# A change to a kernel

A Trainium2 kernel in raw Bass. Each change is traced through the code before it is run; then its result is given, and at the end why.

## The kernel

This version passes the check below. Parts that the changes do not touch are left out, as marked.

~~~python
from contextlib import ExitStack
import concourse.bass as bass
from concourse import mybir
F32 = mybir.dt.float32
F32R = mybir.dt.float32r
BF16 = mybir.dt.bfloat16
I32 = mybir.dt.int32
ALU = mybir.AluOpType
ACT = mybir.ActivationFunctionType
AX = mybir.AxisListType
P = 128
BANK = 512
# ... lines 13 to 15 left out
        self.engine, self.passed = engine, {}
    def wait_ge(self, *events):
        for sem, value in zip(events[::2], events[1::2]):
            if value > self.passed.get(id(sem), 0):
                self.passed[id(sem)] = value
                self.engine.wait_ge(sem, value)
class Sems:
    def __init__(self, nc, ctx):
        self.nc, self.ctx, self.back, self.n = nc, ctx, [], 0
    def take(self):
        if self.back:
            return self.back.pop(0)
        self.n += 1
        return self.ctx.enter_context(self.nc.semaphore(f"s{self.n}")), 0
# ... lines 30 to 32 left out
class Signal:
    def __init__(self, phase, *shape):
        self.sem, self.first = phase.sems.take()
        self.shape, self.made = shape, 0
        phase.signals.append(self)
    def at(self, *index):
        n = 0
        assert len(index) == len(self.shape)
        for size, i in zip(self.shape, index):
            assert 0 <= i < size
            n = n * size + i
        return self.sem, self.first + n + 1
    def up(self, *index):
        assert self.at(*index)[1] == self.first + self.made + 1, (index, self.made)
        self.made += 1
        return self.sem, 1
    def ends(self):
        return [(self.sem, self.first + self.made)]
# ... lines 51 to 54 left out
    def at(self, name):
        return super().at(self.names.index(name))
    def up(self, name):
        assert self.names[self.made] == name, (name, self.made)
        self.made += 1
        return self.sem, 1
class Loads:
    def __init__(self, phase, slots, each=1):
# ... lines 63 to 65 left out
    def at(self, n):
        sem, first = self.slots[n % len(self.slots)]
        return sem, first + 16 * self.each * (n // len(self.slots) + 1)
    def up(self, n):
        k = n % len(self.slots)
        assert self.made[k] // self.each == n // len(self.slots)
        self.made[k] += 1
        return self.slots[k][0], 16
# ... lines 74 to 78 left out
class Banks:
    def __init__(self, psum, first, n):
        self.psum, self.first, self.n, self.next = psum, first, n, 0
        self.free, self.of = {}, {}
    def take(self, *key, width=1):
        self.next = -(-self.next // width) * width
        k = self.first + self.next % self.n
        self.next += width
        self.of[key] = k
        return k
    def freed(self, k):
        return self.free.get(k, (None, 0))
    def view(self, *key):
        return self.psum[:, self.of[key], :]
def f32(ap):
    return ap.bitcast(F32)
def products(pairs):
    out = []
    for (ah, al), (bh, bl) in pairs:
        out += [(al, bh), (ah, bl), (ah, bh)]
    return out
def xattn_block(nc, dims, ins, const, out):
    B, T, D, E, M, NH, I = (dims[k] for k in ("B", "T", "D", "E", "M", "NH", "I"))
    HD, CC = D // NH, E
    CHD = CC // NH
    DT, TT, ET, MT = D // P, T // P, E // P, M // P
    assert T == BANK and D == BANK and M == 2 * BANK and HD == 32 and CHD == 16
    GH = P // HD
# ... lines 107 to 110 left out
    pe, act, dve, pool, sp = queues = [Queue(e) for e in every_engine]
    def alloc(ctx, name, shape, dt=F32):
        return ctx.enter_context(nc.sbuf_tensor(name, shape, dt))
    def allocs(ctx, name, n, shape, dt=F32):
# ... lines 115 to 123 left out
    psum = top.enter_context(nc.psum_tensor("psum", [P, 8, BANK], F32))
    def gemm(o, passes):
        for i, (lhsT, rhs) in enumerate(passes):
            last = nc.tensor.matmul(o, lhsT, rhs, start=(i == 0), stop=(i == len(passes) - 1))
        return last
    def T_(ap_pair, *idx):
        return ap_pair[0][idx], ap_pair[1][idx]
    every = slice(None)
    def tile(i, n=P):
        return slice(i * n, (i + 1) * n)
    def subtract(o, a, b):
        return nc.vector.tensor_tensor(o, a, b, ALU.subtract)
    def scaled(o, src, norm, t, r):
        return nc.vector.scalar_tensor_tensor(out=o, in0=src, scalar=norm_ws[:, norm, t:t + 1], in1=r, op0=ALU.mult,
                                              op1=ALU.mult)
    hT = alloc(top, "hT", [P, B, DT, T])
# ... lines 140 to 144 left out
    norm_ws = alloc(top, "norm_ws", [P, 4, DT])
# ... lines 146 to 165 left out
    with ExitStack() as ph:
# ... lines 167 to 171 left out
        with ExitStack() as setup:
            phase = Phase(sems)
            staging = allocs(setup, "wstage", 4, [P, D])
# ... lines 175 to 203 left out
            def setup_sp():
# ... lines 205 to 221 left out
                cols = ins["mask_cols"].rearrange("p (b t) -> p b t", b=B)
# ... lines 223 to 294 left out
                v.tensor_copy(turn_r[:, :], turn_raw[:, :]).then_inc(*prep.up("turn"))
# ... lines 296 to 307 left out
        phase = Phase(sems)
# ... lines 309 to 320 left out
        rstd = alloc(ph, "n0_rstd", [P, T])
# ... lines 322 to 328 left out
        for n, use in enumerate(turns):
            if use[0] != "S":
                load_of[use] = sum(u[0] != "S" for u in turns[n % 2:n:2]) * 2 + n % 2
        x_hi, x_lo = Signal(phase, B, DT), Signal(phase, B, DT)
# ... lines 333 to 347 left out
        mean_made, rooted, rstd_made = Signal(phase, B - 1), Signal(phase, B - 1), Signal(phase, B - 1)
# ... lines 349 to 352 left out
        def l0_sp():
            def load(kind, b, j, view, src):
                n = turn_of[kind, b, j]
                if n >= 2:
                    sp.wait_ge(*read_at(n - 2))
                nc.sync.dma_start(view(mem_in[n % 2]), src).then_inc(*mem_loaded.up(load_of[kind, b, j]))
# ... lines 359 to 361 left out
                    load("T", b, j, lambda s: s[:, :], ins["ctxT"][b, tile(f), tile(half, T)])
# ... lines 363 to 367 left out
                    src = ins["ctx"][b].rearrange("(t p) e -> p t e", p=P)[:, tile(j, MT // 4), :]
# ... lines 369 to 472 left out
                    a.activation(memT[0][:, f, tile(half, T)], mem_in[turn_of["T", b, j] % 2][:, :], ACT.Copy).then_inc(
                        *memT_hi.up(b, j))
# ... lines 475 to 554 left out
                    subtract(memT[1][:, f, tile(half, T)], mem_in[turn_of["T", b, j] % 2][:, :],
                             f32(memT[0][:, f, tile(half, T)])).then_inc(*memT_lo.up(b, j))
# ... lines 557 to 595 left out
                            v.tensor_tensor(rstd[:, :], rstd[:, :], mem_in[turn_of["S", b - 1, t] % 2][:, :],
                                            ALU.add).then_inc(*square_added.up(b - 1, t - 1))
# ... lines 598 to 641 left out
    with ExitStack() as ph:
        phase = Phase(sems)
# ... lines 644 to 646 left out
        staging = allocs(ph, "qkv_stage", 2, [P, D])
        xs = [pair(ph, f"xn{i}", [P, DT, T]) for i in range(2)]
        tmp = allocs(ph, "xn_tmp", 2, [P, T])
        square = alloc(ph, "n1_sq", [P, T])
        rstd = alloc(ph, "n1_rstd", [P, T])
# ... lines 652 to 661 left out
        steps = {b: ([("sums", ("h", B - 1)), ("finish", ("h", B - 1))] if b == 0 else [])
# ... lines 663 to 674 left out
        mean_made, rooted, rstd_made = (Signal(phase, len(norms)) for _ in range(3))
        normed0_last = Signal(phase, DT)
        scaled_x, x_hi, x_lo = (Signal(phase, B, DT) for _ in range(3))
# ... lines 678 to 730 left out
        def qkv_act():
            a = nc.scalar
            def sums(norm):
# ... lines 734 to 753 left out
            def weight(n):
                w, _, t, part = weights[n]
# ... lines 756 to 801 left out
        def qkv_dve():
            v = nc.vector
            def sums(norm):
# ... lines 805 to 824 left out
            def weight(n):
                w, _, t, part = weights[n]
# ... lines 827 to 836 left out
                v.tensor_tensor(prod[:, :], banks.view("turn", b, i), sin[:, :], ALU.mult).then_inc(*by_sin.up(b, i))
# ... lines 838 to 898 left out
        def qkv_sp():
            def load(n):
                _, name, t, part = weights[n]
                if n >= 2:
                    sp.wait_ge(*w_lo.at(n - 2))
                nc.sync.dma_start(staging[n % 2][:, :], ins[name][tile(t), tile(part, D)]).then_inc(*stage_in.up(n))
# ... lines 905 to 933 left out
    with ExitStack() as ph:
        phase = Phase(sems)
        NEG = 3 * HD
        GROUPS, N = B * DT, B * DT * GH
        PAIRS = N // 2
# ... lines 939 to 946 left out
        sums = allocs(ph, "ssums", 2, [P, T])
        ctx = allocs(ph, "sctx", 2, [P, T])
        xs = pair(ph, "cx", [P, DT, T])
        xe = allocs(ph, "cxe", 2, [P, T])
        sets, accs, outs = Banks(psum, 0, 6), Banks(psum, 6, 1), Banks(psum, 7, 1)
# ... lines 952 to 962 left out
        dense_made, dense_l, dense_set, added = (Signal(phase, B, DT, 2), Signal(phase, B, DT), Signal(phase, B, DT),
# ... lines 964 to 967 left out
        def turned_groups(n):
            return [g for g in range(GROUPS) if n == max(0, 4 * g - 2)]
# ... lines 970 to 974 left out
        def closing(n, after):
            return [p // 2 for p in out_ended(n - after) if p % 2]
        def dense_piece(n):
            b, f = divmod(n - 24, GROUPS)
            return [(b, f)] if 0 <= b < B and f < DT else []
# ... lines 980 to 987 left out
        def self_pe():
# ... lines 989 to 1004 left out
            def values(p, part):
                (b, f), h = divmod(p // 2, DT), 2 * (p % 2)
                if part == 0:
                    k = accs.take("out", p)
                    pe.wait_ge(*accs.freed(k))
                    accs.free[k] = ctx_out.at(p) + sums_out.at(p)
                k = accs.of["out", p]
                pe.wait_ge(*exped.at(2 * p + 1))
                pe.wait_ge(*v_loaded.at(b))
                pe.wait_ge(*ones_set.at())
                for j in ((0, 3), (1, 2))[part]:
                    w = T - j * P
                    cols = slice(at_of[w], at_of[w] + w)
                    for i in range(4):
                        head = (f * GH + h + i % 2) * HD
                        o = nc.tensor.matmul(psum[tile(i, HD), k, j * P:T],
                                             v_in[b % 2][:, j, head:head + HD] if i < 2 else ones[:, :],
                                             probs[(2 * p + i % 2) % 5][:, cols], start=(j == 0), stop=(j == 2),
                                             skip_group_check=True)
                o.then_inc(*out_made.up(p, part))
            def dense(b, f):
# ... lines 1026 to 1104 left out
        def self_dve():
# ... lines 1106 to 1109 left out
            for n in range(STEPS):
# ... lines 1111 to 1150 left out
                for half in range(2):
                    for g in closing(n, half):
                        cols = tile(half, T // 2)
# ... lines 1154 to 1169 left out
        def self_sp():
            def load(g):
                b, f = divmod(g, DT)
                if g >= 3:
                    sp.wait_ge(*col_made.at(GH * (g - 3) + GH - 1))
                for tile_, part, order in ((q_in[g % 3], 0, (0, 1, 0)), (k_in[g % 3], 1, (0, 0, 1))):
                    for j, hl in enumerate(order):
                        nc.sync.dma_start(f32(tile_[j * HD:(j + 1) * HD, :, :]),
                                          self_qk[b, part, f, hl, :, :].rearrange("(h r) t -> r h t", h=GH)).then_inc(
                            *loaded.up(g))
# ... lines 1180 to 1211 left out
    with ExitStack() as ph:
        KR = 3 * CHD
        HP = P // 2
        PAIRS, PAR = 2, 2
        VW = 2 * CHD
        GROUPS = B * NH // 4
        U = PAIRS * MT
        N = GROUPS * U
        GPT = P // (4 * CHD)
        SLOTS = 3
# ... lines 1222 to 1224 left out
        v_rows = alloc(ph, "xv_rows", [P, MT, 4 * CHD])
# ... lines 1226 to 1239 left out
        with ExitStack() as mid:
            phase = Phase(sems)
            wcq = pair(mid, "wcq", [P, DT, CC])
            staging = allocs(mid, "cq_stage", 4, [P, CC])
            squares = allocs(mid, "n2_sq", 2, [P, T])
            rstd = allocs(mid, "n2_rstd", B, [P, T])
# ... lines 1246 to 1251 left out
            mean_made, rooted, rstd_made = Signal(phase, B), Signal(phase, B), Signal(phase, B)
            scaled_x, x_hi, x_lo = Signal(phase, B, DT), Signal(phase, B, DT), Signal(phase, B, DT)
# ... lines 1254 to 1309 left out
            def queries_dve():
# ... lines 1311 to 1314 left out
                def halves(b):
                    for t in range(DT):
# ... lines 1317 to 1319 left out
                        scaled(tmp[t][:, :], hT[:, b, t, :], 2, t, rstd[b][:, :]).then_inc(*scaled_x.up(b, t))
# ... lines 1321 to 1323 left out
                for b in range(B):
                    for t in range(1, DT):
# ... lines 1326 to 1328 left out
                        v.tensor_tensor(rstd[b][:, :], rstd[b][:, :], squares[(b * (DT - 1) + t - 1) % 2][:, :],
                                        ALU.add).then_inc(*square_added.up(b, t - 1))
                for t in range(DT):
                    dve.wait_ge(*w_hi.at(t))
                    subtract(wcq[1][:, t, :], staging[t][:, :], f32(wcq[0][:, t, :])).then_inc(*w_lo.up(t))
                for b in range(B):
                    dve.wait_ge(*rooted.at(b))
                    v.reciprocal(rstd[b][:, :], rstd[b][:, :]).then_inc(*rstd_made.up(b))
                halves(0)
                for b in range(B):
                    if b + 1 < B:
                        halves(b + 1)
                    for i in range(ET):
                        dve.wait_ge(*q_hi.at(b, i))
                        subtract(q_out[i % 2][1][:, :], banks.view("q", b, i), f32(q_out[i % 2][0][:, :])).then_inc(
# ... lines 1344 to 1349 left out
        phase = Phase(sems)
        phase.signals += phase0.signals
        wcd = pair(ph, "wcd", [P, ET, D])
        parts = allocs(ph, "xmax", 2, [P, PAR, U])
        peaks = allocs(ph, "xpeak", 2, [P, U])
        neg = [pair(ph, f"xneg{i}", [U, P]) for i in range(2)]
        raw = allocs(ph, "xraw", 2, [P, T])
        ctx = allocs(ph, "xctx", 2, [P, T])
        sums = allocs(ph, "xsums", 2, [P, T])
# ... lines 1359 to 1364 stand in the diff
        up_w = [tuple(k[:, :, :].rearrange("p a m -> p (a m)")[:, tile(half, UP)].rearrange("p (t i) -> p t i", i=P)
                      for half in range(2)) for k in k_in[1:] + k_in[:1]]
        down_w = [(q[:, 0, :], q[:, 1, :]) for q in q_in[1:] + q_in[:1]]
        values0 = v_in[0][:, :, :, :].rearrange("p a b c -> p (a b c)")
# ... lines 1369 to 1375 stand in the diff
        FULL = GROUPS // 2
        L_MLP, V_MLP = ("l_gate", "l_up", "l_down"), ("v_gate", "v_up", "v_down")
        wcd_in, wcd_hi, wcd_lo = Loads(phase, 2), Signal(phase, ET), Signal(phase, ET)
        loaded, v_loaded, neg_in = Loads(phase, SLOTS, each=12), Loads(phase, 1), Loads(phase, 2, each=4)
        row_made, maxed = Signal(phase, N), Signal(phase, N)
        topped, peaks_turned, neg_hi, neg_lo = (Signal(phase, GROUPS) for _ in range(4))
        col_made, exped, out_made = Signal(phase, N), Signal(phase, N), Signal(phase, N // PAIRS)
        spread = Signal(phase, GROUPS)
        raw_out, compacted = Signal(phase, GROUPS), Loads(phase, 2, each=8)
# ... lines 1385 to 1402 stand in the diff
                n, range(n + LEAD, min(n + LEAD + 1, N)))
# ... lines 1404 to 1410 stand in the diff
            return [m // U for m in value_unit(n) if m % U == U - 1]
# ... lines 1412 to 1424 stand in the diff
            return early_stage[i][j][:, :].rearrange("p (t i) -> p t i", i=P), [h[:, tile(j, DT), :] for h in up_w[i]]
        def rows_of(i):
            return min(P, I - i * P)
# ... lines 1428 to 1432 left out
        def load_part(names, i, j):
            n, cols = rows_of(i), slice(i * P, i * P + rows_of(i))
# ... lines 1435 to 1437 left out
        def cross_pe():
            def row(m):
# ... lines 1440 to 1442 left out
                k = sets.take("row", m, width=2)
                pe.wait_ge(*loaded.at(g))
                pe.wait_ge(*sets.freed(k))
                for par in range(PAR):
                    rows = slice(HP * par, HP * par + KR)
                    r = nc.tensor.matmul(psum[:, k + par, :], q_in[g % SLOTS][rows, pr, tile(i)],
                                         k_in[g % SLOTS][rows, pr, tile(half, BANK)], start=True, stop=True)
                r.then_inc(*row_made.up(m))
                sets.free[k] = maxed.at(m)
            def turn(g):
                k = outs.take("peaks", g)
                pe.wait_ge(*topped.at(g))
                pe.wait_ge(*outs.freed(k))
                nc.tensor.transpose(psum[0:U, k, 0:P], peaks[g % 2][:, :], ident[:, :]).then_inc(*peaks_turned.up(g))
                outs.free[k] = neg_lo.at(g)
            def values(m):
                g, u = divmod(m, U)
                t = u // PAIRS
                pe.wait_ge(*spread.at(g))
                pe.wait_ge(*v_ones.at(g % 2))
                if t == 0:
                    k = accs.take("out", g)
                    pe.wait_ge(*accs.freed(k))
                    accs.free[k] = raw_out.at(g)
                k = accs.of["out", g]
                pe.wait_ge(*exped.at(m))
                for h in range(PAIRS * PAR):
                    pr, par = divmod(h, PAR)
                    o = nc.tensor.matmul(psum[tile(h, 32), k, :], v_in[g % 2][:, t, h, :],
                                         probs[(m - 1 + pr) % 4][:, tile(par, T)], start=(t == 0), stop=(t == MT - 1),
                                         skip_group_check=True)
                o.then_inc(*out_made.up(m // PAIRS))
            first = {}
            first_passes = [products([(T_(up_w[0], every, part * DT + t, every), (normed(0, 0, t), normed(1, 0, t)))
                                      for t in range(DT)]) for part in range(2)]
            first_products = [(part, i) for part in range(2) for i in range(3 * DT)]
# ... lines 1479 to 1494 stand in the diff
                        pe.wait_ge(*early_lo.at(0, 1))
                    k = sets.take("col", n, width=2)
                    pe.wait_ge(*neg_in.at(g))
                    pe.wait_ge(*sets.freed(k))
                    for par in range(PAR):
                        rows = slice(HP * par, HP * par + KR + 2)
                        c = nc.tensor.matmul(psum[:, k + par, :], k_in[g % SLOTS][rows, pr, tile(t)],
                                             q_in[g % SLOTS][rows, pr, :], start=True, stop=True)
# ... lines 1503 to 1525 stand in the diff
                    for j in range(TT):
# ... lines 1527 to 1538 stand in the diff
                act.wait_ge(*wcd_in.at(i))
                a.activation(wcd[0][:, i, :], staging[i][:, :], ACT.Copy).then_inc(*wcd_hi.up(i))
            for n in range(-2, STEPS):
                if 0 <= n < N:
                    k = sets.of["col", n]
# ... lines 1544 to 1548 left out
                for g in ending(n):
                    act.wait_ge(*out_made.at(MT * g + MT - 1))
                    if g >= 2:
# ... lines 1552 to 1564 stand in the diff
                    stage, halves = early_part(i, j)
                    act.wait_ge(*early_in.at(3 * i + j))
                    act.wait_ge(*col_made.at(U * (GROUPS - 2 + i) - 1))
                    a.activation(halves[0], stage, ACT.Copy).then_inc(*early_hi.up(i, j))
# ... lines 1569 to 1571 left out
        def cross_dve():
            v = nc.vector
            for i in range(ET):
                dve.wait_ge(*wcd_hi.at(i))
                subtract(wcd[1][:, i, :], staging[i][:, :], f32(wcd[0][:, i, :])).then_inc(*wcd_lo.up(i))
            for n in range(-2, STEPS):
                for m in row_units(n):
                    g, u = divmod(m, U)
                    k = sets.of["row", m]
# ... lines 1581 to 1584 left out
                for g in topped_groups(n):
                    dve.wait_ge(*maxed.at(U * g + U - 1))
                    if g >= 2:
                        dve.wait_ge(*peaks_turned.at(g - 2))
# ... lines 1589 to 1595 stand in the diff
                        dve.wait_ge(*neg_in.at(g - 2))
                    v.tensor_scalar(hi[:, :], psum[0:U, k, 0:P], -1.0, None, ALU.mult).then_inc(*neg_hi.up(g))
# ... lines 1598 to 1620 stand in the diff
                pool.wait_ge(*v_loaded.at(g))
                pool.wait_ge(*v_ones.at(g % 2))
                if g >= 2:
                    pool.wait_ge(*out_made.at(MT * (g - 1) - 1))
                p.tensor_copy(v_in[g % 2][:, :, :, 0:CHD],
                              v_rows[:, :, :].rearrange("p t (h r) -> p t h r", h=4)).then_inc(*spread.up(g))
            def divide(m):
                pool.wait_ge(*compacted.at(m))
                pool.wait_ge(*inverse_in.at(m))
                p.tensor_tensor(ctx[m % 2][:, :], ctx[m % 2][:, :], sums[m % 2][:, :], ALU.mult).then_inc(*divided.up(m))
            def low(m):
                f = m % ET
                pool.wait_ge(*cs_hi.at(m))
                p.tensor_tensor(cs[1][:, f, :], ctx[m % 2][:, :], f32(cs[0][:, f, :]), ALU.subtract).then_inc(
                    *cs_lo.up(m))
            p.memset(power[:, :], -0.5).then_inc(*power_set.up())
            values(0)
# ... lines 1638 to 1664 stand in the diff
                        pool.wait_ge(*rstd_diag.at(b - 1))
                    p.tensor_tensor(rstd_t[:, :], mean_t[:, :], power[:, :], ALU.pow).then_inc(*rstd_made.up(b))
                    pool.wait_ge(*rstd_made.at(b))
                    p.tensor_tensor(staging[0][:, :].rearrange("p (t n) -> p t n", n=P),
# ... lines 1669 to 1675 stand in the diff
                for i, j in EARLY_AT.get(n - 1, []):
                    stage, halves = early_part(i, j)
                    pool.wait_ge(*early_hi.at(i, j))
# ... lines 1679 to 1681 left out
        def cross_sp():
            def load(g):
                b, i = divmod(g, NH // 4)
                f, part0 = i // GPT, (i % GPT) * 4 * CHD
                slot = g % SLOTS
                sp.wait_ge(*pads.at(slot, PAR - 1))
                if g >= SLOTS:
                    sp.wait_ge(*col_made.at(U * (g - SLOTS + 1) - 1))
                for tile_, dram, order in ((q_in[slot], cross_q, (0, 1, 0)), (k_in[slot], cross_k, (0, 0, 1))):
                    for j, hl in enumerate(order):
                        heads = dram[b, f, hl, part0:part0 + 4 * CHD, :].rearrange("(h a r) t -> a r h t", h=PAIRS, a=PAR)
                        for par in range(PAR):
                            nc.sync.dma_start(f32(tile_[HP * par + CHD * j:HP * par + CHD * (j + 1), :, :]),
                                              heads[par]).then_inc(*loaded.up(g))
            def load_values(g):
                b, i = divmod(g, NH // 4)
                if g:
                    sp.wait_ge(*spread.at(g - 1))
# ... lines 1700 to 1702 left out
            def compact(g):
                m, rows = g // 2, HP * (g % 2)
                sp.wait_ge(*raw_out.at(g))
                if g >= 2:
                    sp.wait_ge(*inverse_out.at(g - 2))
                nc.sync.dma_start(sums_t[g % 2][:, :], raw[g % 2][CHD:P:2 * CHD, :]).then_inc(*sums_in.up(g))
                if m >= 2:
                    sp.wait_ge(*cs_lo.at(m - 2))
# ... lines 1711 to 1713 left out
            def store_inverse(g):
                sp.wait_ge(*inverted.at(g))
                nc.sync.dma_start(cross_sums[g].rearrange("h (p c) -> (h p) c", c=4 * T // P),
                                  sums_t[g % 2][:, :]).then_inc(*inverse_out.up(g))
            def load_inverse(g):
                m, rows = g // 2, HP * (g % 2)
                sp.wait_ge(*inverse_out.at(g))
                nc.sync.dma_start(sums[m % 2][rows:rows + HP, :],
                                  cross_sums[g].unsqueeze(1).to_broadcast([4, CHD, T])).then_inc(*inverse_in.up(m))
            for i in range(ET):
                nc.sync.dma_start(staging[i][:, :], ins["cdense_w"][tile(i), :]).then_inc(*wcd_in.up(i))
# ... lines 1725 to 1728 left out
            load(1)
            load(2)
            for n in range(-2, STEPS):
                for g in turned_groups(n):
                    sp.wait_ge(*neg_lo.at(g))
                    for par in range(PAR):
                        for part in range(2):
                            at = HP * par + KR + part
                            row = f32(q_in[g % SLOTS][at:at + 1, :, :]).rearrange("o h (t n) -> o (h t) n", n=P)
# ... lines 1738 to 1755 stand in the diff
                    sp.wait_ge(*out_made.at(MT * (GROUPS - 1) - 1))
                    load_early(0, 2)
                    sp.wait_ge(*cs_lo.at(FULL - 2))
                    for j in range(3):
                        load_early(1, j)
            store_inverse(GROUPS - 1)
            load_inverse(GROUPS - 1)
# ... lines 1763 to 1769 left out
        LAST = B - 1
# ... lines 1771 to 1773 left out
        def expert(phase, names, units, order, prepared, ready, free, early, tails):
            J, NU = len(units), len(order)
# ... lines 1776 to 1782 left out
            down_made, added = Signal(phase, NU, DT), Signal(phase, NU, DT)
# ... lines 1784 to 1792 left out
            def like(view, n, j):
                shape = units[j][2](n).shape
                return view.rearrange("p (b n) -> p b n", b=shape[1]) if len(shape) == 3 else view
            def mlp_sp():
                for i in range(n_early, IT):
# ... lines 1798 to 1803 stand in the diff
                            *(downs_in.up(i - n_early) if j == 2 else ups_in.up(2 * (i - n_early) + j)))
            def mlp_pe():
                def down_product(m):
# ... lines 1807 to 1809 left out
                    for f in range(DT):
                        k = o_banks.take("o", m, f)
                        pe.wait_ge(*hid_lo.at(m))
                        pe.wait_ge(*o_banks.freed(k))
# ... lines 1814 to 1816 left out
                for m, (i, j) in enumerate(order):
                    n, u = rows_of(i), up_w[i % 3]
                    for part in range(2):
                        k = gu_banks.take("gu", m, part)
                        if m >= there:
                            pe.wait_ge(*ready(j))
                            pe.wait_ge(*split(i, 1))
                            pe.wait_ge(*gu_banks.freed(k))
# ... lines 1825 to 1831 left out
            def mlp_act():
                a = nc.scalar
                def weights(i):
                    for j in range(3):
# ... lines 1836 to 1840 left out
                        a.activation(halves[0], stage, ACT.Copy).then_inc(*w_hi.up(i - n_early, j))
# ... lines 1842 to 1857 left out
            def mlp_dve():
# ... lines 1859 to 1875 left out
                for m, (i, j) in enumerate(order):
# ... lines 1877 to 1880 left out
                    v.tensor_tensor(s, psum[0:n, gu_banks.of["gu", m, 1], :], s, ALU.mult).then_inc(*gated.up(m))
                    dve.wait_ge(*gated.at(m))
                    v.tensor_tensor(like(s, n, j), like(s, n, j), units[j][2](n), ALU.mult).then_inc(*masked.up(m))
# ... lines 1884 to 1901 left out
        def tail_pe(m, banks):
            if m == 1:
                pe.wait_ge(*cs_lo.at(FULL - 1))
                for f in range(DT):
                    k = banks.take("dense", f)
                    pe.wait_ge(*banks.freed(k))
                    gemm(psum[:, k, :], products([(T_(wcd, every, t, tile(f)), T_(cs, every, t, every))
                                                  for t in range(ET)])).then_inc(*last_dense.up(f))
                    banks.free[k] = last_added.at(f)
            if m == 2:
                k = banks.take("mean", width=4)
                pe.wait_ge(*last_sum.at(DT - 2))
                pe.wait_ge(*banks.freed(k))
                gemm(psum[:, k, :], [(mean_w[:, :], rstd[:, :])]).then_inc(*last_mean.up())
                banks.free[k] = last_root.at()
        def tail_act(m, banks):
# ... lines 1918 to 1924 stand in the diff
                    act.wait_ge(*last_added.at(t))
                    if t == DT - 1:
                        act.wait_ge(*last_sum.at(0))
                    a.activation(last_tmp[(t - 1) % 2][:, :] if t else rstd[:, :], hT[:, LAST, t, :],
                                 ACT.Square).then_inc(*last_square.up(t))
            if m == 2:
                act.wait_ge(*last_mean.at())
                a.activation(rstd[:, :], banks.view("mean"), ACT.Sqrt, bias=eps_col[:, 0:1]).then_inc(*last_root.up())
                for t in range(DT):
                    act.wait_ge(*last_scaled.at(t))
                    a.activation(normed(0, LAST, t), last_tmp[t % 2][:, :], ACT.Copy).then_inc(*last_hi.up(t))
        def tail_dve(m, banks):
# ... lines 1937 to 1939 left out
            if m == 1:
                for f in range(DT):
                    dve.wait_ge(*last_dense.at(f))
                    v.tensor_tensor(hT[:, LAST, f, :], hT[:, LAST, f, :], banks.view("dense", f), ALU.add).then_inc(
                        *last_added.up(f))
                for t in range(1, DT):
# ... lines 1946 to 1948 left out
                    v.tensor_tensor(rstd[:, :], rstd[:, :], last_tmp[(t - 1) % 2][:, :], ALU.add).then_inc(
                        *last_sum.up(t - 1))
            if m == 2:
                dve.wait_ge(*last_root.at())
                v.reciprocal(rstd[:, :], rstd[:, :]).then_inc(*last_inverse.up())
                dve.wait_ge(*last_inverse.at())
                for t in range(DT + 1):
                    if t < DT:
                        if t >= 2:
                            dve.wait_ge(*last_lo.at(t - 2))
                        scaled(last_tmp[t % 2][:, :], hT[:, LAST, t, :], 3, t, rstd[:, :]).then_inc(*last_scaled.up(t))
# ... lines 1960 to 1967 left out
        free = {k: exped.at(N - 1) for k in range(6)}
        free.update({6: accs.freed(6), 7: outs.freed(7)})
        phase = Phase(sems)
# ... lines 1971 to 2007 left out
def constants(T, D, NH):
# ... lines 2009 to 2014 left out
    turn = np.zeros((P, P), np.float32)
    for j in range(P):
        half = j % HD < HD // 2
        turn[j + HD // 2 if half else j - HD // 2, j] = -1.0 if half else 1.0
    at = np.arange(P)
# ... lines 2020 to 2026 left out
def kernel(**inputs):
# ... lines 2028 to 2040 left out
    B, D, T = arrays["xT"].shape
    M, E = arrays["ctx"].shape[1:]
# ... lines 2043 to 2053 left out
~~~

## The check

Each version is built for the chip and then run in the instruction-level simulator with its race detector on. The run must end, and the outputs must be finite and agree with the reference within bounds. A version can fail by a data race, a semaphore race, a deadlock, NaN or inf, wrong values, a read of memory that it has not written, or a refusal by the build. The simulator fills memory that was never written with NaN and refuses most reads of bytes that still belong to an earlier tile.

## Change 1, to the kernel above

~~~diff
--- before.py
+++ after.py
@@ -1359,6 +1359,7 @@
         cs = pair(ph, "cctx", [P, ET, T])
         staging = allocs(ph, "cd_stage", 2, [P, D])
         rstd = alloc(ph, "n3_rstd", [P, T])
+        up_first = alloc(ph, "up_first", [P, D])
         sums_t = allocs(ph, "xsums_t", 2, [P, 4 * T // P])
         mean_t, rstd_t, power = (alloc(ph, f"n3_{name}", [P, TT]) for name in ("mean", "root", "power"))
         UP = 2 * DT * P
@@ -1369,7 +1370,7 @@
         up_stage = [flat.rearrange("p (t i) -> p t i", i=P) for flat in (
             values0[:, 0:D], values0[:, D:2 * D], ctx[0][:, :], sums[0][:, :])]
         down_stage = staging
-        early_stage = [(staging[0], staging[1], values0[:, 0:D]), (ctx[0], sums[0], values0[:, D:2 * D])]
+        early_stage = [(v_rows[:, :, :].rearrange("p t w -> p (t w)"), up_first, values0[:, 0:D]), (ctx[0], sums[0], values0[:, D:2 * D])]
         inner = ph.enter_context(ExitStack())
         probs = allocs(inner, "xprobs", 4, [P, 2 * T])
         sets, accs, outs = Banks(psum, 0, 6), Banks(psum, 6, 1), Banks(psum, 7, 1)
@@ -1385,18 +1386,17 @@
         sums_in, inverted = Loads(phase, 2), Signal(phase, GROUPS)
         inverse_out, inverse_in = Loads(phase, 2), Loads(phase, 2, each=2)
         divided, cs_hi, cs_lo = (Signal(phase, FULL) for _ in range(3))
-        dense_made, added = Signal(phase, B, DT), Signal(phase, B, DT)
+        dense_made, added = Signal(phase, B - 1, DT, 2), Signal(phase, B - 1, DT, 2)
         square, square_sum = Signal(phase, B - 1, DT), Signal(phase, B - 1, DT - 1)
         mean_made, mean_out, rstd_made = Signal(phase, B - 1), Signal(phase, B - 1), Signal(phase, B - 1)
         rstd_diag, rstd_spread = Signal(phase, B - 1), Signal(phase, B - 1)
-        power_set = Signal(phase)
+        power_set, rstd_out, times_rstd = Signal(phase), Signal(phase, B - 1), Signal(phase, B - 1, DT)
         scaled_x, x_hi, x_lo = Signal(phase, B - 1, DT), Signal(phase, B - 1, DT), Signal(phase, B - 1, DT)
         EARLY = 2
         early_in, first_up = Loads(phase, 3 * EARLY), Signal(phase, 2)
         early_hi, early_lo = Signal(phase, EARLY, 3), Signal(phase, EARLY, 3)
-        LEAD = U + 6
+        LEAD = U + 7
         STEPS = N + 2
-        NORM_AT = 4 * U + 21
         EARLY_AT = {N - 20: [(0, 0)], N - 19: [(0, 1)], N - 10: [(0, 2)], N - 9: [(1, 0)], N - 8: [(1, 1)], N - 7: [(1, 2)]}
         def row_units(n):
             return {-2: range(U), -1: range(U, U + 2), 0: range(U + 2, LEAD + 1)}.get(
@@ -1404,7 +1404,9 @@
         def topped_groups(n):
             return [g for g in range(GROUPS) if n == max(-2, U * g + U - 1 - LEAD)]
         def turned_groups(n):
-            return [g for g in range(GROUPS) if n == max(-1, U * g + U - LEAD + 1)]
+            return [g for g in range(GROUPS) if n == max(-1, U * g - 6)]
+        def negated_groups(n):
+            return [g for g in range(GROUPS) if n == max(-1, U * g - 5)]
         def value_unit(n):
             return [n - 2] if 0 <= n - 2 < N and n % PAIRS == PAIRS - 1 else []
         def ending(n):
@@ -1412,13 +1414,13 @@
         def closing(n, after):
             return [g // 2 for g in ending(n - after) if g % 2]
         def dense_piece(n):
-            b, f = divmod(n - 4 * U - 20, 4 * U)
-            return [(b, f)] if 0 <= b < B and f < DT else []
+            steps = (84, 86, 88, 92, 94, 96, 98, 100)
+            return [(b, p // 2, p % 2) for b in range(B - 1) for p, k in enumerate(steps) if n == 4 * U * b + k]
         def spread_group(n):
             g, u = divmod(n, U)
             return [g + 1] if u == 4 and g + 1 < GROUPS else []
-        def norm_step(n, *after):
-            return [(b, i) for b in range(B - 1) for i, k in enumerate(after) if n == 4 * U * b + NORM_AT + k]
+        def norm_step(n, *steps):
+            return [(b, i) for b in range(B - 1) for i, k in enumerate(steps) if n == 4 * U * b + k]
         def early_part(i, j):
             if j == 2:
                 return early_stage[i][j][:, :], list(down_w[i])
@@ -1479,16 +1481,16 @@
             for n in range(-2, STEPS):
                 for m in row_units(n):
                     row(m)
-                for g in turned_groups(n):
-                    turn(g)
+                rows_done = n + LEAD >= N
                 for m in value_unit(n):
-                    values(m)
+                    if not rows_done:
+                        values(m)
                 if 0 <= n < N:
                     g, u = divmod(n, U)
                     t, pr = divmod(u, PAIRS)
                     if "hidden" in first:
                         sets.next += 2 * (sets.next % 6 == 0)
-                    elif n >= N - 16 and sets.next % 6 == 0:
+                    elif n >= N - 18 and sets.next % 6 == 0:
                         first["hidden"] = sets.take("hidden", width=2)
                         pe.wait_ge(*sets.freed(first["hidden"]))
                         pe.wait_ge(*x_lo.at(0, DT - 1))
@@ -1503,23 +1505,28 @@
                     c.then_inc(*col_made.up(n))
                     sets.free[k] = exped.at(n)
                     if "hidden" in first:
-                        for part, i in first_products[:2]:
+                        for part, i in first_products[:4 * (n % 2 == 0)]:
                             u = nc.tensor.matmul(psum[:, part, :], *first_passes[part][i], start=(i == 0),
                                                  stop=(i == 3 * DT - 1))
                             if i == 3 * DT - 1:
                                 u.then_inc(*first_up.up(part))
-                        del first_products[:2]
-                for b, f in dense_piece(n):
-                    k = outs.take("dense", b, f)
+                        del first_products[:4 * (n % 2 == 0)]
+                for m in value_unit(n):
+                    if rows_done:
+                        values(m)
+                for g in turned_groups(n):
+                    turn(g)
+                for b, f, half in dense_piece(n):
+                    cols = tile(half, T // 2)
                     pe.wait_ge(*cs_lo.at(b * ET + ET - 1))
                     pe.wait_ge(*wcd_lo.at(ET - 1))
-                    pe.wait_ge(*outs.freed(k))
-                    gemm(psum[:, k, :], products([(T_(wcd, every, t, tile(f)), T_(cs, every, t, every))
-                                                  for t in range(ET)])).then_inc(*dense_made.up(b, f))
-                    outs.free[k] = added.at(b, f)
+                    pe.wait_ge(*outs.freed(outs.first))
+                    gemm(psum[:, outs.first, cols], products([(T_(wcd, every, t, tile(f)), T_(cs, every, t, cols))
+                                                              for t in range(ET)])).then_inc(*dense_made.up(b, f, half))
+                    outs.free[outs.first] = added.at(b, f, half)
                 if n == N - 1:
                     assert first["hidden"] == 0 and not first_products
-                for b, _ in norm_step(n, 8):
+                for b, _ in norm_step(n, 108):
                     k = outs.take("mean", b)
                     pe.wait_ge(*square_sum.at(b, DT - 2))
                     pe.wait_ge(*outs.freed(k))
@@ -1527,12 +1534,12 @@
                         m = nc.tensor.matmul(psum[:, k, j:j + 1], rstd[:, tile(j)], mean_w[:, 0:1], start=True, stop=True)
                     m.then_inc(*mean_made.up(b))
                     outs.free[k] = mean_out.at(b)
-                for b, _ in norm_step(n, 13):
+                for b, _ in norm_step(n, 112):
                     k = outs.take("rstd", b)
                     pe.wait_ge(*rstd_diag.at(b))
                     pe.wait_ge(*outs.freed(k))
                     gemm(psum[:, k, :], [(mean_w[:, :], staging[0][:, :])]).then_inc(*rstd_spread.up(b))
-                    outs.free[k] = scaled_x.at(b, DT - 1)
+                    outs.free[k] = rstd_out.at(b)
         def cross_act():
             a = nc.scalar
             for i in range(ET):
@@ -1552,13 +1559,16 @@
                         act.wait_ge(*compacted.at(g // 2 - 1))
                         act.wait_ge(*sums_in.at(g - 2))
                     a.activation(raw[g % 2][:, :], accs.view("out", g), ACT.Copy).then_inc(*raw_out.up(g))
-                for m in closing(n, 13):
+                for m in closing(n, 15):
                     b, f = divmod(m, ET)
                     act.wait_ge(*divided.at(m))
                     if b:
-                        act.wait_ge(*dense_made.at(b - 1, DT - 1))
+                        act.wait_ge(*dense_made.at(b - 1, DT - 1, 1))
                     a.activation(cs[0][:, f, :], ctx[m % 2][:, :], ACT.Copy).then_inc(*cs_hi.up(m))
-                for b, t in norm_step(n, 15, 16, 18, 19):
+                for b, _ in norm_step(n, 113):
+                    act.wait_ge(*rstd_spread.at(b))
+                    a.activation(rstd[:, :], outs.view("rstd", b), ACT.Copy).then_inc(*rstd_out.up(b))
+                for b, t in norm_step(n, 116, 118, 122, 124):
                     act.wait_ge(*scaled_x.at(b, t))
                     a.activation(normed(0, b, t), staging[t % 2][:, :], ACT.Copy).then_inc(*x_hi.up(b, t))
                 for i, j in EARLY_AT.get(n, []):
@@ -1589,7 +1599,7 @@
                     v.tensor_reduce(peaks[g % 2][:, :].rearrange("p (a u) -> p a u", a=PAR),
                                     parts[g % 2][:, :, :].rearrange("p a (u h) -> p a u h", h=2), AX.X,
                                     ALU.max).then_inc(*topped.up(g))
-                for g in turned_groups(n):
+                for g in negated_groups(n):
                     k, (hi, lo) = outs.of["peaks", g], neg[g % 2]
                     dve.wait_ge(*peaks_turned.at(g))
                     if g >= 2:
@@ -1598,23 +1608,19 @@
                     dve.wait_ge(*neg_hi.at(g))
                     v.scalar_tensor_tensor(out=lo[:, :], in0=psum[0:U, k, 0:P], scalar=-1.0, in1=f32(hi[:, :]),
                                            op0=ALU.mult, op1=ALU.subtract).then_inc(*neg_lo.up(g))
-                for b, f in dense_piece(n - 1):
-                    dve.wait_ge(*dense_made.at(b, f))
-                    v.tensor_tensor(hT[:, b, f, :], hT[:, b, f, :], outs.view("dense", b, f), ALU.add).then_inc(
-                        *added.up(b, f))
-                for g in ending(n - 5):
+                for b, f, half in dense_piece(n - 1):
+                    cols = tile(half, T // 2)
+                    dve.wait_ge(*dense_made.at(b, f, half))
+                    v.tensor_tensor(hT[:, b, f, cols], hT[:, b, f, cols], psum[:, outs.first, cols], ALU.add).then_inc(
+                        *added.up(b, f, half))
+                for g in ending(n - 8):
                     invert(g)
-                for b, _ in norm_step(n, 9):
+                for b, _ in norm_step(n, 109):
                     dve.wait_ge(*mean_made.at(b))
                     if b:
                         dve.wait_ge(*rstd_made.at(b - 1))
                     v.tensor_scalar(mean_t[:, :], outs.view("mean", b)[:, 0:TT], EPS, 1.0 / D ** 2, ALU.add,
                                     ALU.mult).then_inc(*mean_out.up(b))
-                for b, t in norm_step(n, 14, 15, 17, 18):
-                    dve.wait_ge(*rstd_spread.at(b))
-                    if t >= 2:
-                        dve.wait_ge(*x_lo.at(b, t - 2))
-                    scaled(staging[t % 2][:, :], hT[:, b, t, :], 3, t, outs.view("rstd", b)).then_inc(*scaled_x.up(b, t))
         def cross_pool():
             p = nc.gpsimd
             def values(g):
@@ -1638,27 +1644,27 @@
             for n in range(-2, STEPS):
                 for g in spread_group(n):
                     values(g)
-                for m in closing(n, 12):
+                for m in closing(n, 14):
                     divide(m)
-                for m in closing(n, 13):
+                for m in closing(n, 15):
                     low(m)
-                for b, t in norm_step(n, 3, 5, 6):
+                for b, t in norm_step(n, 88, 94, 98, 102):
+                    h = hT[:, b, t, :]
+                    pool.wait_ge(*added.at(b, t, 1))
+                    if t == 0 and b:
+                        pool.wait_ge(*times_rstd.at(b - 1, DT - 1))
+                    elif t == 1:
+                        pool.wait_ge(*(x_lo.at(b - 1, DT - 1) if b else wcd_lo.at(ET - 1)))
+                    elif t == DT - 1:
+                        pool.wait_ge(*square_sum.at(b, 0))
+                    p.tensor_tensor(staging[(t - 1) % 2][:, :] if t else rstd[:, :], h, h, ALU.mult).then_inc(
+                        *square.up(b, t))
+                for b, t in norm_step(n, 95, 99, 103):
                     pool.wait_ge(*square.at(b, t + 1))
                     if t:
                         pool.wait_ge(*square_sum.at(b, t - 1))
                     p.tensor_tensor(rstd[:, :], rstd[:, :], staging[t % 2][:, :], ALU.add).then_inc(*square_sum.up(b, t))
-                for b, t in norm_step(n, 0, 1, 2, 4):
-                    h = hT[:, b, t, :]
-                    pool.wait_ge(*added.at(b, t))
-                    if t == 0 and b:
-                        pool.wait_ge(*mean_made.at(b - 1))
-                    elif t == 1 and not b:
-                        pool.wait_ge(*wcd_lo.at(ET - 1))
-                    elif t == DT - 1:
-                        pool.wait_ge(*square_sum.at(b, 0))
-                    p.tensor_tensor(staging[(t - 1) % 2][:, :] if t else rstd[:, :], h, h, ALU.mult).then_inc(
-                        *square.up(b, t))
-                for b, _ in norm_step(n, 10):
+                for b, _ in norm_step(n, 110):
                     pool.wait_ge(*mean_out.at(b))
                     pool.wait_ge(*power_set.at())
                     if b:
@@ -1669,7 +1675,17 @@
                                     ident[:, :].unsqueeze(1).to_broadcast([P, TT, P]),
                                     rstd_t[:, :].unsqueeze(2).to_broadcast([P, TT, P]), ALU.mult).then_inc(
                         *rstd_diag.up(b))
-                for b, t in norm_step(n, 16, 17, 19, 20):
+                for b, t in norm_step(n, 114, 116, 119, 122):
+                    pool.wait_ge(*rstd_out.at(b))
+                    if t >= 2:
+                        pool.wait_ge(*x_lo.at(b, t - 2))
+                    p.tensor_tensor(staging[t % 2][:, :], hT[:, b, t, :], rstd[:, :], ALU.mult).then_inc(
+                        *times_rstd.up(b, t))
+                for b, t in norm_step(n, 115, 117, 121, 123):
+                    pool.wait_ge(*times_rstd.at(b, t))
+                    p.tensor_scalar(staging[t % 2][:, :], staging[t % 2][:, :], norm_ws[:, 3, t:t + 1], 1.0, ALU.mult,
+                                    ALU.mult).then_inc(*scaled_x.up(b, t))
+                for b, t in norm_step(n, 118, 120, 124, 125):
                     pool.wait_ge(*x_hi.at(b, t))
                     p.tensor_tensor(normed(1, b, t), staging[t % 2][:, :], f32(normed(0, b, t)), ALU.subtract).then_inc(
                         *x_lo.up(b, t))
@@ -1738,18 +1754,18 @@
                             nc.sync.dma_start(row, f32(neg[g % 2][part][tile(par, U // 2), :])).then_inc(*neg_in.up(g))
                 for g in ending(n):
                     compact(g)
-                    if g + SLOTS < GROUPS:
-                        load(g + SLOTS)
-                for g in ending(n - 7):
+                for g in ending(n - 9):
                     store_inverse(g)
-                for g in ending(n - 9):
+                for g in ending(n - 11):
                     load_inverse(g)
                 if 0 <= n < N:
                     g, u = divmod(n, U)
                     if u == 0 and g + 1 < GROUPS:
                         load_values(g + 1)
+                    if u == U - 1 and g + SLOTS < GROUPS:
+                        load(g + SLOTS)
                 if n == N - 22:
-                    sp.wait_ge(*x_lo.at(B - 2, DT - 1))
+                    sp.wait_ge(*spread.at(GROUPS - 1))
                     load_early(0, 0)
                     load_early(0, 1)
                 if n == N - 14:
@@ -1798,6 +1814,7 @@
                     for j in range(3):
                         if i < 2 * n_early:
                             sp.wait_ge(*split(n_early - 1, 2))
+                            sp.wait_ge(*x_lo.at(LAST - 1, DT - 1))
                         elif i >= 2:
                             sp.wait_ge(*split(i - 2, j))
                         nc.sync.dma_start(*load_part(names, i, j)).then_inc(
@@ -1918,7 +1935,7 @@
             a = nc.scalar
             if m == 0:
                 act.wait_ge(*divided.at(FULL - 1))
-                act.wait_ge(*dense_made.at(LAST - 1, DT - 1))
+                act.wait_ge(*dense_made.at(LAST - 1, DT - 1, 1))
                 a.activation(cs[0][:, ET - 1, :], ctx[(FULL - 1) % 2][:, :], ACT.Copy).then_inc(*cs_hi.up(FULL - 1))
             if m == 1:
                 for t in range(DT):
~~~

### Trace

1. The diff, in order.
 - `up_first` is a new [P, D] SBUF tensor. `early_stage[0]` becomes `v_rows`, `up_first`, `values0[:, 0:D]`, and no longer uses `staging`.
 - `dense_made` and `added` get shape (B-1, DT, 2). `rstd_out` and `times_rstd` are new signals. LEAD becomes U+7 and NORM_AT goes.
 - `turned_groups` moves, `negated_groups` is new, and `dense_piece` gives half tiles.
 - PE: `values` follows the column product once rows are done, `hidden` starts from N-18, four first products go on even n, and dense, mean, rstd use bank 7.
 - ACT: copies "rstd" from bank 7 into `rstd`. DVE: loses `scaled`, and `invert` moves to n-8.
 - Pool: norm steps move, with a two-step scale through `staging`. SP: `load` moves to u == U-1, `store_inverse` to n-9, `load_inverse` to n-11, and the wait at N-22 becomes `spread`.
 - `mlp_sp` gains an `x_lo` wait. `tail_act` gets the third index.

2. Sizes. NH = 16, ET = 2, DT = 4, MT = 8, U = 16. B is not printed. In the self phase a batch is DT*GH = 16 steps, yet `dense_piece` there uses `divmod(n - 24, GROUPS)` with GROUPS = B*DT; a batch period of 16 matches B = 4. So GROUPS = 16, N = 256, FULL = 8, LEAD = 23, STEPS = 258. This matters for the next step.

3. Does `pe.wait_ge(*x_lo.at(0, DT - 1))` block PE ahead of its own producer? That x_lo comes at Pool step 125, after PE's "rstd" at 112. At N = 256 the wait cannot come before n = 238, so there is no cycle. (With B = 2 it would be a cycle at n = 110 to 112, but the period above speaks against B = 2.)

4. `hidden` bank. Before n = 238, 256 row takes and 238 column takes give `sets.next` = 988, remainder 4. At 239 it is 990, remainder 0, so `hidden` takes banks 0 and 1. The 24 passes go four at a time at 240, 242, ..., 250, so `assert first["hidden"] == 0 and not first_products` holds at 255. Columns then alternate pairs 2 and 4 with `sets.freed`.

5. Rows. Step -2 gives 0..15, -1 gives 16, 17, 0 gives 18..23, 1 gives 24, and the last, 255, is at 232. Topped is at 16g-8, where row 16g+15 is made. Turn is at 16g-6 on PE and SP, and negation at 16g-5 on DVE. For g = 0 the steps are -2, -1, -1. Column 16g follows, waiting `neg_in.at(g)`. No wait points at a later step of the waiting chain.

6. `load(g + SLOTS)` at n = 16g+15 waits `col_made.at(U * (g - SLOTS + 1) - 1)` with the new g, which is this group's last column. Group 3 is loaded at 15 and first read by row 48 at step 25. In general the load is at 16g'-33 and the read at 16g'-23. One of SP's blocks before it is `neg_lo` at 16g-6, met by DVE and PE without SP's later work. The neg rows for the slot are written after that load's `col_made` wait. Closed.

7. `values` after the column product. `values(n-2)` needs exped(n-2). Column n needs at worst exped(n-2) on its bank pair, and the exp of unit n needs its probs slot free from unit n-4, whose values went out by step n-1. At n = 257 the loop still reaches `values(255)`, outside the `0 <= n < N` block. The exp's own wait lines are left out; nothing printed forms a cycle.

8. Bank 7. Users for b = 0: dense 84, 86, 88, turn 90, dense 92..100, turn 106, mean 108, rstd 112, turn 122. Each waits `outs.freed` of the one before: `added`, `neg_lo`, `mean_out` or `rstd_out`. Could the second half's start flag damage the first half? The Trainium skill's page on PSUM says the flag clears the written-bits of the whole bank, not data, and half 0 has stopped and been added before half 1 starts. No collision either: `pe.wait_ge(*outs.freed(outs.first))` separates DVE's read from PE's write.

9. Dense timing. cs_lo(2b+1) comes at 64b+80 and dense starts at 64b+84. ACT rewrites `cs[0]` at 64b+112 only past `dense_made.at(b - 1, DT - 1, 1)`; Pool rewrites `cs[1]` past `cs_hi`. Signals rise in (b, f, half) order, as the step tuple gives. For b = 2 the last piece is 228, so B-1 batches fill the signal exactly. LAST is done in `tail_pe`.

10. Pool squares. Tile t needs `added.at(b, t, 1)`, from DVE at 87, 93, 97, 101, against 88, 94, 98, 102. Square 1 writes `staging[0]`, square 2 `staging[1]`, square 3 `staging[0]` after `square_sum.at(b, 0)` (step 95). For b > 0 square 1 waits x_lo(b-1, 3), which covers all earlier reads of both slots; for b = 0 `wcd_lo`. Square 0 overwrites `rstd` after times_rstd(b-1, 3).

11. `rstd` has three writers: Pool's sums, ACT's copy, and the next square. PE reads it for the mean; mean_out waits mean_made, rstd_diag waits mean_out, rstd_spread waits rstd_diag, and ACT waits rstd_spread. So ACT's write is behind PE's read. In the tail, ACT writes `rstd` again after its own waits on scaled_x(2, 3), which follow the last Pool read.

12. Scaling. `times_rstd` at 114, 116, 119, 122, scaling at 115, 117, 121, 123, x_hi at 116, 118, 122, 124, x_lo at 118, 120, 124, 125. Tile 2 waits x_lo(b, 0), issued at 118, before 119; tile 3 waits x_lo(b, 1), issued at 120. `staging[0]` was PE's operand for rstd_spread, and `rstd_out` is behind that. All Pool operands here (`hT`, `rstd`, `staging`, `norm_ws`, `normed`) are SBUF, so the skill's rule against Pool in PSUM is kept; that is why ACT copies first. The in-place scale waits `times_rstd.at(b, t)`, which orders it after the multiply that wrote `staging[t % 2]`. For b = 2 it ends at 253.

13. Early weights. `v_rows` is 8*64 = 512 elements, equal to D. Its last reader is spread(15), at Pool step 228; SP waits it at 234, and that spread waited `v_loaded`. `up_first` has no other user. ACT at 236, 237 waits `early_in` and column 223, Pool splits at 237, 238, and PE needs it at 239. At 242 SP waits out_made(119), made at PE step 241, and cs_lo(6), at Pool 240. Pool gets there: divide(6) at 239 needs load_inverse(13), at SP 236.

14. Inversion. g = 14 ends at 241, inverted at 249, stored 250, loaded 252, all below 258. Group 15 stays after the loop. `sums_t[g % 2]` is reused past `inverse_out.at(g - 2)`. Closed.

15. Experts. `free` for bank 7 is now rstd_out(2), its true last reader. `staging` becomes `down_stage`; with SP's earlier wait gone, `sp.wait_ge(*x_lo.at(LAST - 1, DT - 1))` restores it before the first load. Does PE see `normed` of batches 1 and 2 complete? The old SP wait implied it; now `pe.wait_ge(*ready(j))` may carry it, and its definition is left out. That is the one unproved place. Space grows 2 KiB; the total cannot be formed.

16. Weighing. No printed line gives a race, a cycle or an illegal operand. The riskiest new access is the DMA into `v_rows` at 234, closed by `sp.wait_ge(*spread.at(GROUPS - 1))`. The remaining doubt is the unseen `ready` and the space total. The forecast is a pass.

Verdict before the run: it passes the check (chance of passing: 75 in 100).

### Result

The version passed the check. It also gave the right result on a Trainium2 chip.

## Why change 1 passed

A near version failed with a data race:

~~~text
PsumBankConflict: PSUM bank conflict (core 0): PE WRITE(psum) and the earlier DVE READ(psum) both use PSUM bank 7, partitions 0-31, and nothing orders them: the earlier instruction is DVE instruction #1162 and engine PE is only synchronized with DVE instructions through #1161.
Prior Instruction I-13246 : DVE TensorTensor wait:S[s38]>=589 out=[dt.float32@hT_set:[[8192, 128], [1, 256]]] in=[dt.float32@hT_set:[[8192, 128], [1, 256]], dt.float32@psum_set+3584:[[4096, 128], [1, 256]]] op=AluOpType.add  update:S[s39]++1
[cut]
~~~

From that version to this one (the hunks that bear on the fault; 8 others are left out):

~~~diff
--- before.py
+++ after.py
@@ -1456,5 +1456,4 @@
                 pe.wait_ge(*topped.at(g))
                 pe.wait_ge(*outs.freed(k))
-                pe.wait_ge(*halves_free.get(0, ()))
                 nc.tensor.transpose(psum[0:U, k, 0:P], peaks[g % 2][:, :], ident[:, :]).then_inc(*peaks_turned.up(g))
                 outs.free[k] = neg_lo.at(g)
@@ -1476,5 +1475,5 @@
                                          skip_group_check=True)
                 o.then_inc(*out_made.up(m // PAIRS))
-            first, halves_free = {}, {}
+            first = {}
             first_passes = [products([(T_(up_w[0], every, part * DT + t, every), (normed(0, 0, t), normed(1, 0, t)))
                                       for t in range(DT)]) for part in range(2)]
@@ -1523,14 +1522,12 @@
                     pe.wait_ge(*wcd_lo.at(ET - 1))
                     pe.wait_ge(*outs.freed(outs.first))
-                    pe.wait_ge(*halves_free.get(half, ()))
                     gemm(psum[:, outs.first, cols], products([(T_(wcd, every, t, tile(f)), T_(cs, every, t, cols))
                                                               for t in range(ET)])).then_inc(*dense_made.up(b, f, half))
-                    halves_free[half] = added.at(b, f, half)
+                    outs.free[outs.first] = added.at(b, f, half)
                 if n == N - 1:
                     assert first["hidden"] == 0 and not first_products
-                for b, _ in norm_step(n, 104):
+                for b, _ in norm_step(n, 108):
                     k = outs.take("mean", b)
                     pe.wait_ge(*square_sum.at(b, DT - 2))
-                    pe.wait_ge(*added.at(b, DT - 1, 1))
                     pe.wait_ge(*outs.freed(k))
                     for j in range(TT):
~~~

The easiest place to break is PSUM bank 7, which now takes half-width dense products, turns, the mean and rstd. A half tile uses its own columns, but the Trainium skill's PSUM page forbids two engines in one bank and quadrant at once, disjoint columns included. That rule decides the case, and the message reports it.

Here every dense half runs `pe.wait_ge(*outs.freed(outs.first))` and then sets `outs.free[outs.first] = added.at(b, f, half)`. So half 1 waits for DVE's addition of half 0, and the next half 0 waits for half 1.

The near version instead waited `halves_free.get(half, ())` and set `halves_free[half] = added.at(b, f, half)`, so each half waited only for its own columns. The message's DVE add reads `psum_set+3584` with 256 elements; 3584 is 7*512, the left half of bank 7. The PE instruction is not printed; likely it is the half-1 product of the same tile, since its own wait does not reach the half-0 add. That fits "through #1161" against #1162. A turn is unlikely, because it waited `halves_free.get(0, ())`. With the shared entry, turn and mean are also covered by `outs.freed(k)`, and the separate waits can go. The version gave the right result on the chip.

The trace in hindsight. The forecast was right. Step 8 decided it: it listed bank 7's users in order (84, 86, 88, turn 90, 92 to 100, turn 106, mean 108, rstd 112, turn 122), and named `outs.freed(outs.first)` as what keeps PE's write from DVE's read. The near version's message shows what happens when the halves are freed apart.



Step 15 left `ready` unseen and the space total unformed; the pass settles both for the build and simulator, and the chip run gave right values. Step 7 left the exp's wait lines unseen. B = 4 in step 2 was inferred from the self phase's period, not printed.

To carry over. When one PSUM bank's tile is split into column halves, check that each PE write waits for the other engine's last read of the whole bank, not only of its own columns.
